# A change to a kernel

A Trainium2 kernel in raw Bass. Each change is traced through the code before it is run; then its result is given, and at the end why.

## The inputs

From the reference program:

~~~python
kernel_name = 'mk_cond_resid_d2_seqx_r2_b4e9fa'
~~~

The reference program's inputs, by name, type and shape:

~~~text
x: float32 [8, 512, 512]
cond_256: float32 [8, 128]
mask_SxS_bk1: bool [512, 512]
L0_cond_Wq: float32 [512, 512]
L0_cond_Wk: float32 [512, 512]
L0_cond_Wv: float32 [512, 512]
L0_cond_Wo: float32 [512, 512]
L0_cond_rms_scale: float32 [512]
L0_cond_Wc: float32 [1024, 128]
L0_cond_bc: float32 [1024]
L1_cond_q_right: float32 [4, 128]
L1_cond_spectral_gate: float32 [1, 1, 1, 128]
~~~

## The kernel

This version passes the check below. Parts that the changes do not touch are left out, as marked.

~~~python
from contextlib import ExitStack
import concourse.bass as bass
from concourse import mybir
ALU = mybir.AluOpType
ACT = mybir.ActivationFunctionType
AX_X = mybir.AxisListType.X
F32 = mybir.dt.float32
F32R = mybir.dt.float32r
BF16 = mybir.dt.bfloat16
U8 = mybir.dt.uint8
P = 128
B, S, E = 8, 512, 512
H, D = 16, 32
C = 128
KC = E // P
TC = S // P
HG = P // D
# ... lines 18 to 29 stand in the diff
def f32(ap):
# ... lines 31 to 54 stand in the diff
        def sem(name):
            return ctx.enter_context(nc.semaphore(name))
        x_raw = [raw[:, 0], raw[:, 1]]
        w_raw = [raw[:, 2], raw[:, 3]]
# ... lines 59 to 61 left out
        x_lo = sb("x_lo", [P, 2, KC, S], F32R)
        qk_hi = [late[:, j, :].bitcast(F32R) for j in range(4)]
        qk_lo = [late[:, 4 + j, :].bitcast(F32R) for j in range(4)]
        v_out = sb("v_out", [P, 4, E], F32)
# ... lines 66 to 73 stand in the diff
        nan_part = sb("nan_part", [P, 1], F32)
# ... lines 75 to 82 left out
        mod = sb("mod", [B, 2 * E], F32)
        quat = sb("quat", [P, 12, C], F32)
        square = sb("square", [P, 12, C], F32)
# ... lines 86 to 88 left out
        left = w_raw[0].rearrange("p k (i d) -> p k i d", i=4)
        right = w_raw[1].rearrange("p k (j d) -> p k j d", j=4)
        mod_ps = ctx.enter_context(nc.psum_tensor("mod_ps", [P, 3, 512], F32))
        loaded = sem("loaded")
# ... lines 93 to 107 left out
        v_stored = [sem(f"v_stored{i}") for i in range(4)]
# ... lines 109 to 115 stand in the diff
            def load_x(b, p):
                sp.dma_start(x_raw[p], xT[b].rearrange("(k p) t -> p k t", p=P)).then_inc(x_in[p], 16)
            def load_w(n):
                sp.dma_start(w_raw[n % 2], wT[W_ORDER[n]].rearrange("(k p) e -> p k e", p=P)).then_inc(w_in[n % 2], 16)
            for k in range(KC):
                sp.dma_start(w_raw[0][:, k], wT[W_ORDER[0]][k * P:(k + 1) * P, :]).then_inc(first_in[k], 16)
                sp.dma_start(x_raw[0][:, k], xT[0, k * P:(k + 1) * P, :]).then_inc(first_in[k], 16)
            load_w(1)
# ... lines 124 to 130 stand in the diff
            sp.dma_start(gate_b[:, :], gate.partition_broadcast(P)).then_inc(loaded, 16)
            sp.dma_start(wc[:, :], wcT).then_inc(loaded, 16)
            sp.dma_start(bc8[:, :], bc.partition_broadcast(B)).then_inc(loaded, 16)
            sp.dma_start(rms8[:, :], rms_scale.partition_broadcast(B)).then_inc(loaded, 16)
# ... lines 135 to 140 left out
            def store_qk(b, which, g):
                sp.wait_ge(qk_lo_ready, QKT * b + NG * which + g + 1)
                to = scr["qk"[which]][b * NG + g]
# ... lines 144 to 174 left out
        def _(act):
# ... lines 176 to 183 left out
            def batch(b, p, more, first=False):
# ... lines 185 to 192 left out
                for m in range(QKT):
# ... lines 194 to 196 left out
                    act.activation(qk_hi[m % 4], proj[:, m % 4, :], ACT.Copy,
                                   scale=QSCALE if m < NG else 1.0).then_inc(qk_hi_ready, 1)
# ... lines 199 to 212 left out
        def _(dve):
# ... lines 214 to 234 left out
            done = [0]
            def link(ins):
                done[0] += 1
                ins.then_inc(dve_step, 1)
# ... lines 239 to 245 stand in the diff
            link(dve.tensor_scalar(row_nan[:, :], row_nan[:, :], 0.0, None, ALU.mult))
            dve.tensor_reduce(nan_part[:, :], row_nan[:, :], AX_X, ALU.add).then_inc(nan_ready, 1)
            dve.wait_ge(sig_exp, 1)
            link(dve.tensor_scalar(c_sig[:, :], c_sig[:, :], 1.0, None, ALU.add))
            link(dve.reciprocal(c_sig[:, :], c_sig[:, :]))
            dve.tensor_tensor(c_silu[:, :], cT[:, :], c_sig[:, :], ALU.mult).then_inc(silu_ready, 1)
# ... lines 252 to 263 left out
        def _(pe):
            def passes(out, hi, lo, other_hi, other_lo, first=False):
                for k in range(KC):
# ... lines 267 to 270 left out
                    last = pe.matmul(out, lo(k), other_hi(k), start=False, stop=(k == KC - 1))
                last.then_inc(projected, 1)
            def batch(b, p, first=False):
                for c in range(VT):
# ... lines 275 to 279 left out
                    passes(proj[:, c, :], lambda k: x_hi[:, p, k, t], lambda k: x_lo[:, p, k, t],
                           lambda k: w_hi[2][:, k, :], lambda k: w_lo[2][:, k, :],
                           first=first and c == 0)
# ... lines 283 to 305 left out
        def _(pool):
            done = [0]
            def link(ins):
                done[0] += 1
                ins.then_inc(pool_step, 1)
                pool.wait_ge(pool_step, done[0])
# ... lines 312 to 343 left out
            for k in range(4):
                for j in range(4):
                    q, sign = by_right[k][j]
                    last = pool.tensor_scalar(right[:, k, j, :], quat[:, 8 + q, :], float(sign), 0.0, ALU.mult, ALU.add)
            link(last)
            for k in range(4):
                to = rot if k == 0 else term
                for j in range(4):
                    last = pool.tensor_tensor(to[:, j], left[:, k], right[:, k, j, :].unsqueeze(1).to_broadcast([P, 4, C]),
                                              ALU.mult)
                link(last)
                if k > 0:
                    link(pool.tensor_tensor(rot[:, :, :, :], rot[:, :, :, :], term[:, :, :, :], ALU.add))
# ... lines 357 to 363 stand in the diff
        def ps(name, shape):
# ... lines 365 to 382 stand in the diff
        x_s = late[:, 4:6, :]
        scaled = sb("scaled", [P, E])
        junk = sb("junk", [P, E], BF16)
# ... lines 386 to 390 left out
        tail_inv_rms = sb("tail_inv_rms", [P, TC])
# ... lines 392 to 414 stand in the diff
        scaled_ready = sem("scaled_ready")
# ... lines 416 to 437 stand in the diff
        tail_mean, tail_rstd = sem("tail_mean"), sem("tail_rstd")
        tail_shifted, tail_summed = sem("tail_shifted"), sem("tail_summed")
# ... lines 440 to 464 stand in the diff
                sp.dma_start(mod[:, b % 2], mod_scr[b].partition_broadcast(P)).then_inc(mod_in[b % 2], 16)
            def load_x(b, c):
                if TC * b + c >= 2:
                    sp.wait_ge(rotated, TC * b + c - 1)
                sp.dma_start(x_s[:, c % 2], x[b, c * P:(c + 1) * P, :]).then_inc(x_in[c % 2], 16)
# ... lines 470 to 502 stand in the diff
            for j in range(2):
                sp.wait_ge(stored[j], 16 * CHUNKS // 2)
            for c in range(TC):
# ... lines 506 to 644 stand in the diff
                    dve.wait_ge(mod_in[b % 2], 16 * (b // 2 + 1))
                dve.wait_ge(squared, m + 1)
                if m > 0:
                    dve.wait_ge(summed, m)
                dve.tensor_tensor(scaled[:, :], y_ps[:, :], mod[:, b % 2, E:], ALU.mult).then_inc(scaled_ready, 1)
            def residual(m):
                c = m % TC
                dve.wait_ge(scaled_ready, m + 1)
                dve.wait_ge(rstd_ready, m + 1)
# ... lines 654 to 694 stand in the diff
                dve.wait_ge(tail_mixed, i + 1)
                dve.tensor_tensor(tail_mix[:, 0:2, :], tail_mix[:, 0:2, :], tail_mix[:, 2:4, :],
                                  ALU.add).then_inc(tail_paired, 1)
                dve.wait_ge(tail_paired, i + 1)
# ... lines 699 to 718 stand in the diff
            for c in (2, 3):
# ... lines 720 to 738 stand in the diff
                if m > 0:
                    act.wait_ge(squared, m)
                if m >= 2:
# ... lines 742 to 776 stand in the diff
                if c == 0:
                    pool.wait_ge(mod_in[b % 2], 16 * (b // 2 + 1))
                pool.wait_ge(x_in[c % 2], 16 * (m // 2 + 1))
                pool.tensor_tensor(x_s[:, c % 2], x_s[:, c % 2], mod[:, b % 2, 0:E], ALU.add).then_inc(shifted, 1)
# ... lines 781 to 786 stand in the diff
                if m >= 2:
                    pool.wait_ge(summed, m - 1)
                pool.tensor_tensor(rstd[:, c % 2:c % 2 + 1], mean_sq[:, c % 2:c % 2 + 1], neg_half[:, :],
                                   ALU.pow).then_inc(rstd_ready, 1)
            def rotate(m):
                c = m % TC
                pool.wait_ge(summed, m + 1)
                if m >= 2:
                    pool.wait_ge(stored[c % 2], 16 * (m // 2))
                if m >= 1:
                    pool.wait_ge(rotated, m)
                rotation_products(pool, mix, x_s[:, c % 2]).then_inc(mixing, 1)
                pool.wait_ge(mixing, m + 1)
                pool.tensor_tensor(mix[:, 0:2, :], mix[:, 0:2, :], mix[:, 2:4, :], ALU.add).then_inc(paired, 1)
                pool.wait_ge(paired, m + 1)
# ... lines 802 to 811 stand in the diff
                    split(u - 1)
                if u > NG:
# ... lines 814 to 822 stand in the diff
                    pool.tensor_tensor(tail_x[c], tail_x[c], mod[:, 1, 0:E], ALU.add).then_inc(tail_shifted, 1)
                cols = slice(2 * pair, 2 * pair + 2)
                pool.wait_ge(tail_squared, 2 * pair + 2)
                pool.tensor_scalar(tail_mean_sq[:, cols], tail_sum_sq[:, cols], 1.0 / E, RMS_EPS,
                                   ALU.mult, ALU.add).then_inc(tail_mean, 1)
                pool.wait_ge(tail_mean, pair + 1)
# ... lines 829 to 842 stand in the diff
    with ExitStack() as ctx:
# ... lines 844 to 850 stand in the diff
            pass
# ... lines 852 to 860 stand in the diff
    from concourse.bass_utils import run_bass_kernel_spmd
    def laid(a):
        return np.ascontiguousarray(a)
    nc = bacc.Bacc("TRN2", target_bir_lowering=False, num_devices=1)
    x, cond = np.asarray(inputs["x"]), np.asarray(inputs["cond_256"])
    arrays = {
        "x": laid(x),
        "xT": laid(x.transpose(0, 2, 1)),
# ... lines 869 to 875 stand in the diff
        "woT": laid(np.asarray(inputs["L0_cond_Wo"]).T),
        "rms_scale": laid(inputs["L0_cond_rms_scale"]),
        "wcT": laid(np.asarray(inputs["L0_cond_Wc"]).T),
        "bc": laid(inputs["L0_cond_bc"]),
        "q_right": laid(np.asarray(inputs["L1_cond_q_right"]).reshape(-1)),
        "gate": laid(np.asarray(inputs["L1_cond_spectral_gate"]).reshape(-1)),
    }
# ... lines 883 to 889 stand in the diff
    return r.results[0]["out_0"]
~~~

## The check

Each version is built for the chip and then run in the instruction-level simulator with its race detector on. The run must end, and the outputs must be finite and agree with the reference within bounds. A version can fail by a data race, a semaphore race, a deadlock, NaN or inf, wrong values, a read of memory that it has not written, or a refusal by the build. The simulator fills memory that was never written with NaN and refuses most reads of bytes that still belong to an earlier tile.

## Change 1, to the kernel above

~~~diff
--- before.py
+++ after.py
@@ -18,12 +18,12 @@
 NG = H // HG
 U = B * NG
 TILES = TC * HG
-RB = 3
-RING, BANKS = 12, 3
-AHEAD, TURN_AFTER = 23, 18
-VALUE_AT, PROJECT_AT, SQUARE_AT = 3, 8, 15
-RESCALE_AT, SUMS_AT, VALUES_AT, RESIDUAL_AT = 5, 6, 7, 12
-PAIR_AT, TOTAL_AT = (1, 9), (12, 4)
+N = U * TILES
+RING, SLOTS = 12, HG + 1
+SCORE_AHEAD, MASK_AHEAD, EXP_AHEAD = 10, 6, 4
+VALUE_AT, SCALE_AT, PROJECT_AT = 2, 2, 3
+NORM_AT, INVERT_AT, RESCALE_AT, RESIDUAL_AT, SQUARE_AT = 4, 0, 1, 2, 0
+BURST, SKIPS = 4, (4, 9, 14)
 MASKED = 1e30
 QSCALE = -float(D) ** -0.5
 RMS_EPS, NORM_EPS = 1e-6, 1e-8
@@ -31,24 +31,21 @@
     return ap.bitcast(F32)
 class Rows:
     def __init__(self, nc, ctx, scr):
-        self.q = [ctx.enter_context(nc.sbuf_tensor(f"q_rows{i}", [P, HG, S], F32R)) for i in range(2)]
-        self.k = [ctx.enter_context(nc.sbuf_tensor(f"k_rows{i}", [P, HG, S], F32R)) for i in range(2)]
-        self.q_in = [ctx.enter_context(nc.semaphore(f"q_in{i}")) for i in range(RB)]
-        self.k_in = [ctx.enter_context(nc.semaphore(f"k_in{i}")) for i in range(RB)]
+        self.q = ctx.enter_context(nc.sbuf_tensor("q_rows", [P, 2, HG, S], F32R))
+        self.k = ctx.enter_context(nc.sbuf_tensor("k_rows", [P, 2, HG, S], F32R))
+        self.q_in = [ctx.enter_context(nc.semaphore(f"q_in{i}")) for i in range(2)]
+        self.k_in = [ctx.enter_context(nc.semaphore(f"k_in{i}")) for i in range(2)]
         self.scr = scr
-    def add_third(self, nc, ctx):
-        self.q.append(ctx.enter_context(nc.sbuf_tensor("q_rows2", [P, HG, S], F32R)))
-        self.k.append(ctx.enter_context(nc.sbuf_tensor("k_rows2", [P, HG, S], F32R)))
     def load(self, sp, u):
-        p = u % RB
-        for r in range(3):
+        p = u % 2
+        for r in range(4):
             rows = slice(r * D, (r + 1) * D)
-            sp.dma_start(f32(self.q[p][rows]),
+            sp.dma_start(f32(self.q[rows, p]),
                          self.scr["q"][u, r % 2].rearrange("(i d) t -> d i t", d=D)).then_inc(self.q_in[p], 16)
-            sp.dma_start(f32(self.k[p][rows]),
+            sp.dma_start(f32(self.k[rows, p]),
                          self.scr["k"][u, r // 2].rearrange("(i d) t -> d i t", d=D)).then_inc(self.k_in[p], 16)
-def projections(nc, xT, wT, scr, raw, rows, late, qk_stored, wo_hi, wo_lo, mask, maskT, condT, cond, wcT, bc, rms_scale,
-                q_right, gate, mod_scr, mask_bias, maskT_bias, rot, ident):
+def projections(nc, xT, wT, scr, raw, rows, late, qk_stored, wo_hi, wo_lo, mask, condT, cond, wcT, bc, rms_scale,
+                q_right, gate, mod_scr, mask_bias, rot, ident):
     with ExitStack() as ctx:
         def sb(name, shape, dt):
             return ctx.enter_context(nc.sbuf_tensor(name, shape, dt))
@@ -66,8 +63,6 @@
         proj = ctx.enter_context(nc.psum_tensor("proj", [P, 4, 512], F32))
         mask_words = sb("mask_words", [P, TC, S // 4], mybir.dt.int32)
         mask_u8 = mask_words[:, :, :].bitcast(U8)
-        maskT_words = sb("maskT_words", [P, TC, S // 4], mybir.dt.int32)
-        maskT_u8 = maskT_words[:, :, :].bitcast(U8)
         row_least = sb("row_least", [P, TC], F32)
         row_open = sb("row_open", [P, TC], F32)
         row_nan = sb("row_nan", [P, TC], F32)
@@ -109,7 +104,7 @@
         VT, QKT = TC, 2 * NG
         TASKS = VT + QKT
         W_ORDER = (2, 0, 1, 3)
-        LOADED = 16 * 9
+        LOADED = 16 * 8
         block = ctx.enter_context(nc.Block())
         @block.sync
         def _(sp):
@@ -124,7 +119,6 @@
             sp.wait_ge(first_lo, 2 * KC)
             load_w(2)
             sp.dma_start(mask_words[:, :, :], mask.rearrange("(c p) t -> p c t", p=P)).then_inc(loaded, 16)
-            sp.dma_start(maskT_words[:, :, :], maskT.rearrange("(c p) t -> p c t", p=P)).then_inc(loaded, 16)
             sp.dma_start(cT[:, :], condT).then_inc(loaded, 16)
             sp.dma_start(quat[:, 0:8, :], cond.partition_broadcast(P)).then_inc(loaded, 16)
             sp.dma_start(quat[:, 8:12, :], q_right.partition_broadcast(P)).then_inc(loaded, 16)
@@ -239,7 +233,6 @@
                 dve.wait_ge(dve_step, done[0])
             dve.wait_ge(loaded, LOADED)
             link(dve.tensor_scalar(mask_bias[:, :, :], mask_u8, MASKED, None, ALU.mult))
-            link(dve.tensor_scalar(maskT_bias[:, :, :], maskT_u8, MASKED, None, ALU.mult))
             link(dve.tensor_reduce(row_least[:, :], mask_bias[:, :, :], AX_X, ALU.min))
             link(dve.tensor_scalar(row_open[:, :], row_least[:, :], MASKED / 2, None, ALU.is_lt))
             link(dve.reciprocal(row_nan[:, :], row_open[:, :]))
@@ -357,7 +350,7 @@
             for i in range(4):
                 last = pool.tensor_scalar(rot[:, i, i, :], rot[:, i, i, :], 1.0, 1.0, ALU.mult, ALU.add)
             last.then_inc(rot_ready, 1)
-def attention(nc, x, scr, rows, late, qk_stored, mod_scr, out, mask_bias, maskT_bias, rot, ident, wo_hi, wo_lo):
+def attention(nc, x, scr, rows, late, qk_stored, mod_scr, out, mask_bias, rot, ident, wo_hi, wo_lo):
     with ExitStack() as ctx:
         def sb(name, shape, dt=F32):
             return ctx.enter_context(nc.sbuf_tensor(name, shape, dt))
@@ -365,18 +358,15 @@
             return ctx.enter_context(nc.psum_tensor(name, shape, F32))
         def sem(name):
             return ctx.enter_context(nc.semaphore(name))
-        rows.add_third(nc, ctx)
         v_sb = sb("v_sb", [P, 2, TC, E])
-        weights = sb("weights", [P, RING, S])
-        least = sb("least", [P, 2, TC, HG])
-        least_parts = sb("least_parts", [P, TC, P])
-        least_rows = sb("least_rows", [2 * HG, S])
-        pair_sum = sb("pair_sum", [P, HG, S])
-        ones = sb("ones", [P, D])
-        sums_T = sb("sums_T", [P, S // D, D])
-        inv = sb("inv", [P, S // D])
+        probs = sb("probs", [P, RING, S])
+        turned_probs = sb("turned_probs", [P, SLOTS, TC, S])
+        den = sb("den", [P, 2, HG, TC])
+        least = sb("least", [P, 2, TILES])
+        inv = sb("inv", [P, HG, TC])
+        inv_d = sb("inv_d", [P, TC, HG, D])
         inv_T = sb("inv_T", [P, S])
-        o_T = sb("o_T", [P, 2, S])
+        o_T = sb("o_T", [P, S])
         o_hi = sb("o_hi", [P, 2, NG, S], F32R)
         o_lo = sb("o_lo", [P, 2, NG, S], F32R)
         mod = sb("mod_b", [P, 2, 2 * E])
@@ -392,23 +382,20 @@
         neg_half = sb("minus_half", [P, 1])
         mix = late[:, 0:4, :]
         acc = late[:, 6:8, :]
-        row_ps = ps("row_ps", [P, 2, 512])
-        score_ps = ps("score_ps", [P, BANKS, 512])
+        score_ps = ps("score_ps", [P, 4, 512])
+        turn_ps = ps("turn_ps", [P, 2, 512])
         value_ps = ps("value_ps", [P, 512])
-        sum_ps = ps("sum_ps", [P, 512])
         y_ps = ps("y_ps", [P, 512])
         v_in = [sem(f"v_in{i}") for i in range(2)]
         mod_in = [sem(f"mod_in{i}") for i in range(2)]
         x_in = [sem(f"xc_in{i}") for i in range(2)]
         stored = [sem(f"stored{i}") for i in range(2)]
-        least_in = [sem(f"least_in{i}") for i in range(RB)]
-        consts_set, minus_set, banks_set = sem("consts_set"), sem("minus_set"), sem("banks_set")
-        row_filled, row_taken = sem("row_filled"), sem("row_taken")
-        hi_split, parts_ready = sem("hi_split"), sem("parts_ready")
-        mask_set, scored, exped = sem("mask_set"), sem("scored"), sem("exped")
-        valued, paired_up, totalled = sem("valued"), sem("paired_up"), sem("totalled")
-        sums_turned, inverted, inv_turned = sem("sums_turned"), sem("inverted"), sem("inv_turned")
-        o_scaled, o_hi_ready, o_ready = sem("o_scaled"), sem("o_hi_ready"), sem("o_ready")
+        scored, masked, exped, turned = sem("scored"), sem("masked"), sem("exped"), sem("turned")
+        out_act, out_dve = sem("out_act"), sem("out_dve")
+        inverted, spread = sem("inverted"), sem("spread")
+        scale_turned, scale_out = sem("scale_turned"), sem("scale_out")
+        valued, normed = sem("valued"), sem("normed")
+        o_hi_ready, o_ready = sem("o_hi_ready"), sem("o_ready")
         y_ready = sem("y_ready")
         squared = sem("squared")
         mean_ready, rstd_ready = sem("mean_ready"), sem("rstd_ready")
@@ -416,22 +403,34 @@
         shifted = sem("shifted")
         summed = sem("summed")
         half_set = sem("half_set")
+        passed = sem("passed")
         mixing = sem("mixing")
         paired = sem("paired")
         rotated = sem("rotated")
+        def place(n):
+            return n + (n + TILES - SCALE_AT) // TILES - 1
+        def scale_place(u):
+            return place(min(TILES * (u + 1) + SCALE_AT, N) - 1) + 1
+        AT = {place(n): n for n in range(N)}
+        def by_act(n):
+            return n % 2 == 1
+        def place_free(eng, at):
+            if at in AT and by_act(AT[at]):
+                eng.wait_ge(out_act, AT[at] // 2 + 1)
+            elif at in AT:
+                eng.wait_ge(out_dve, AT[at] // 2 + 1)
+            elif at >= 0:
+                eng.wait_ge(scale_out, (at + 1) // (TILES + 1))
+        def take_waits(eng):
+            eng.sem_inc(passed, 1)
         def rotation_products(eng, to, chunk):
             return eng.tensor_tensor(to.rearrange("p j (i d) -> p j i d", i=4), rot[:, :, :, :],
                                      chunk.rearrange("p (j d) -> p j d", j=4).unsqueeze(2).to_broadcast([P, 4, 4, C]),
                                      ALU.mult)
-        def row_place(n):
-            return n + max(0, (n - TURN_AFTER - 1 + TILES) // TILES)
-        def turn_place(u):
-            return min(TILES * u + TURN_AFTER + 1, TILES * U) + u
-        tail_scaled = [weights[:, c, :] for c in range(TC)]
-        tail_out = [weights[:, TC + c, :] for c in range(TC)]
-        tail_mix = weights[:, 2 * TC:3 * TC, :]
+        tail_scaled = [turned_probs[:, 0, c, :] for c in range(TC)]
+        tail_mix = probs[:, 0:TC, :]
+        tail_out = [probs[:, TC + c, :] for c in range(TC)]
         tail_x = [v_sb[:, 0, c, :] for c in range(TC)]
-        tail_y = [row_ps[:, 0, :], row_ps[:, 1, :], score_ps[:, 0, :], score_ps[:, 1, :]]
         tail_in = [sem(f"tail_in{c}") for c in range(TC)]
         tail_stored = [sem(f"tail_stored{c}") for c in range(TC)]
         tail_squared, tail_scaled_ready = sem("tail_squared"), sem("tail_scaled_ready")
@@ -440,25 +439,19 @@
         tail_mixed, tail_paired = sem("tail_mixed"), sem("tail_paired")
         dve_rotated = sem("dve_rotated")
         BY_POOL = 1
-        ROTATED = {0: 1, 2: 2, 3: 3}
+        ROTATED = {0: 2, 2: 3, 3: 4}
         CHUNKS = TC * (B - 1)
-        ALL_VALUED = TC * U
         block = ctx.enter_context(nc.Block())
         @block.sync
         def _(sp):
             def load_unit(u):
-                if u >= RB:
-                    sp.wait_ge(scored, TILES * (u - RB + 1))
+                if u >= 2:
+                    sp.wait_ge(scored, TILES * (u - 1))
                 rows.load(sp, u)
             def load_v(b):
                 if b >= 2:
-                    sp.wait_ge(valued, TC * NG * (b - 1))
+                    sp.wait_ge(valued, NG * (b - 1))
                 sp.dma_start(v_sb[:, b % 2], scr["v"][b].rearrange("c p e -> p c e")).then_inc(v_in[b % 2], 16)
-            def load_least(u):
-                sp.wait_ge(row_taken, turn_place(u) + 1)
-                for i in range(HG):
-                    sp.dma_start(f32(rows.q[u % RB][3 * D:3 * D + 2, i, :]),
-                                 least_rows[2 * i:2 * i + 2, :]).then_inc(least_in[u % RB], 16)
             def load_mod(b):
                 if b >= 2:
                     sp.wait_ge(summed, TC * (b - 1))
@@ -470,33 +463,30 @@
             def store(b, c):
                 sp.wait_ge(rotated, TC * b + c + 1)
                 sp.dma_start(out[b, c * P:(c + 1) * P, :], acc[:, c % 2]).then_inc(stored[c % 2], 16)
+            load_v(0)
             for j in range(4):
                 sp.wait_ge(qk_stored[j], 16 * 4 * B)
-            load_v(0)
-            load_unit(2)
-            load_least(0)
             for u in range(U):
                 b, g = u // NG, u % NG
-                if u + 2 < U and u > 0:
+                if u + 2 < U:
                     load_unit(u + 2)
+                if g == 0:
+                    load_mod(b)
                 if g == 1 and b + 1 < B:
                     load_v(b + 1)
-                if g == 0:
-                    load_mod(b)
-                if u + 1 < U:
-                    load_least(u + 1)
                 if u >= NG + 2:
                     store((u - NG - 2) // NG, (u - NG - 2) % NG)
                 if u >= NG:
                     load_x(b - 1, g)
-            sp.wait_ge(valued, TC * NG * (B - 1))
+            sp.wait_ge(valued, NG * (B - 1))
             for c in range(TC):
                 sp.dma_start(tail_x[c], x[B - 1, c * P:(c + 1) * P, :]).then_inc(tail_in[c], 16)
-            for c in (TC - 2, TC - 1):
-                store(B - 2, c)
+            store(B - 2, TC - 2)
+            sp.wait_ge(dve_rotated, 1)
+            sp.dma_start(out[B - 2, (TC - 1) * P:TC * P, :], acc[:, 1]).then_inc(stored[1], 16)
             for c in (0, 2, BY_POOL, 3):
                 if c == BY_POOL:
-                    sp.wait_ge(rotated, CHUNKS + 1)
+                    sp.wait_ge(rotated, CHUNKS)
                 else:
                     sp.wait_ge(dve_rotated, ROTATED[c])
                 sp.dma_start(out[B - 1, c * P:(c + 1) * P, :], tail_out[c]).then_inc(tail_stored[c], 16)
@@ -506,139 +496,103 @@
                 sp.wait_ge(tail_stored[c], 16)
         @block.tensor
         def _(pe):
-            def row_scores(n):
-                u, c, i = n // TILES, n % TILES // HG, n % HG
+            def score(n):
+                u, i, c = n // TILES, n % TILES // TC, n % TC
                 if n % TILES == 0:
-                    pe.wait_ge(rows.q_in[u % RB], 48 * (u // RB + 1))
-                    pe.wait_ge(rows.k_in[u % RB], 48 * (u // RB + 1))
-                if row_place(n) >= 2:
-                    pe.wait_ge(row_taken, row_place(n) - 1)
-                pe.matmul(row_ps[:, row_place(n) % 2, :], rows.q[u % RB][0:3 * D, i, c * P:(c + 1) * P],
-                          rows.k[u % RB][0:3 * D, i, :], start=True, stop=True).then_inc(row_filled, 1)
-            def turn_least(u):
-                pe.wait_ge(parts_ready, u + 1)
-                pe.wait_ge(row_taken, turn_place(u) - 1)
+                    pe.wait_ge(rows.q_in[u % 2], 64 * (u // 2 + 1))
+                    pe.wait_ge(rows.k_in[u % 2], 64 * (u // 2 + 1))
+                if n >= 4:
+                    pe.wait_ge(masked, n - 3)
+                pe.matmul(score_ps[:, n % 4, :], rows.q[:, u % 2, i, c * P:(c + 1) * P], rows.k[:, u % 2, i, :],
+                          start=True, stop=True).then_inc(scored, 1)
+            def turn(n):
+                pe.wait_ge(exped, n + 1)
+                place_free(pe, place(n) - 2)
+                for j in range(TC):
+                    last = pe.transpose(turn_ps[:, place(n) % 2, j * P:(j + 1) * P], probs[:, n % RING, j * P:(j + 1) * P],
+                                        ident[:, :])
+                last.then_inc(turned, 1)
+            def turn_scale(u):
+                pe.wait_ge(spread, u + 1)
+                place_free(pe, scale_place(u) - 2)
                 for c in range(TC):
-                    last = pe.transpose(row_ps[:, turn_place(u) % 2, c * P:(c + 1) * P], least_parts[:, c, :], ident[:, :])
-                last.then_inc(row_filled, 1)
-            def score(u, t):
-                j, i = t // HG, t % HG
-                if t == 0:
-                    pe.wait_ge(least_in[u % RB], 64 * (u // RB + 1))
-                    pe.wait_ge(minus_set, RB)
-                pe.wait_ge(mask_set, TILES * u + t + 1)
-                pe.matmul(score_ps[:, (TILES * u + t) % BANKS, :], rows.k[u % RB][0:3 * D + 2, i, j * P:(j + 1) * P],
-                          rows.q[u % RB][0:3 * D + 2, i, :], start=False, stop=True,
-                          skip_group_check=True).then_inc(scored, 1)
-            def value(u, j):
+                    last = pe.transpose(turn_ps[:, scale_place(u) % 2, c * P:(c + 1) * P],
+                                        inv_d[:, c].rearrange("p i d -> p (i d)"), ident[:, :])
+                last.then_inc(scale_turned, 1)
+            def values(u):
                 b, g = u // NG, u % NG
-                if g == 0 and j == 0:
+                if g == 0:
                     pe.wait_ge(v_in[b % 2], 16 * (b // 2 + 1))
-                pe.wait_ge(exped, TILES * u + HG * (j + 1))
-                if j == 0 and u > 0:
-                    pe.wait_ge(o_scaled, u)
-                for i in range(HG):
-                    h = HG * g + i
-                    last = pe.matmul(value_ps[i * D:(i + 1) * D, :], v_sb[:, b % 2, j, h * D:(h + 1) * D],
-                                     weights[:, (TILES * u + HG * j + i) % RING, :], start=(j == 0), stop=(j == TC - 1))
+                pe.wait_ge(out_act, TILES // 2 * (u + 1))
+                pe.wait_ge(out_dve, TILES // 2 * (u + 1))
+                if u > 0:
+                    pe.wait_ge(normed, u)
+                for j in range(TC):
+                    for i in range(HG):
+                        h = HG * g + i
+                        last = pe.matmul(value_ps[i * D:(i + 1) * D, :], v_sb[:, b % 2, j, h * D:(h + 1) * D],
+                                         turned_probs[:, (HG * u + i) % SLOTS, j, :], start=(j == 0), stop=(j == TC - 1))
                 last.then_inc(valued, 1)
-            def total(u, half):
-                pe.wait_ge(paired_up, 2 * u + half + 1)
-                if half == 0 and u > 0:
-                    pe.wait_ge(sums_turned, u)
-                for i in range(HG):
-                    last = pe.matmul(sum_ps[i * D:(i + 1) * D, :], ones[:, :], pair_sum[:, i, :],
-                                     start=(half == 0), stop=(half == 1))
-                last.then_inc(totalled, 1)
-            def project(m, part, to=None):
+            def project(m, part, y):
                 b, c = m // TC, m % TC
                 k, way = part // 3, part % 3
-                if part % 3 == 0:
+                if way == 0:
                     pe.wait_ge(o_ready, NG * b + k + 1)
-                if part == 0 and to is None and m > 0:
+                if part == 0 and 0 < m < CHUNKS:
                     pe.wait_ge(scaled_ready, m)
                 t = slice(c * P, (c + 1) * P)
                 left = o_lo if way == 2 else o_hi
                 right = wo_lo if way == 1 else wo_hi
-                last = pe.matmul(y_ps[:, :] if to is None else to, left[:, b % 2, k, t], right[:, k, :], start=(part == 0), stop=(part == 11))
+                last = pe.matmul(y, left[:, b % 2, k, t], right[:, k, :], start=(part == 0), stop=(part == 11))
                 if part == 11:
                     last.then_inc(y_ready, 1)
-            for k in range(BANKS):
-                last = pe.matmul(score_ps[:, k, :], wo_hi[:, 0, 0:P], wo_hi[:, 0, :], start=True, stop=True)
-            last.then_inc(banks_set, 1)
-            pe.wait_ge(consts_set, 2)
-            for n in range(AHEAD):
-                row_scores(n)
-                if n == TURN_AFTER:
-                    turn_least(0)
-            for u in range(U):
-                for t in range(TILES):
-                    n = TILES * u + t + AHEAD
-                    if n < TILES * U:
-                        row_scores(n)
-                    if n % TILES == TURN_AFTER % TILES and u + 1 < U:
-                        turn_least(u + 1)
-                    score(u, t)
-                    if t % HG == VALUE_AT and TILES * u + t >= HG + VALUE_AT:
-                        done = TILES * u + t - HG - VALUE_AT
-                        value(done // TILES, done % TILES // HG)
-                    if t == TOTAL_AT[1] and u > 0:
-                        total(u - 1, 1)
-                    if t == TOTAL_AT[0]:
-                        total(u, 0)
-                    if u >= NG and PROJECT_AT <= t < PROJECT_AT + 6:
-                        for part in (2 * (t - PROJECT_AT), 2 * (t - PROJECT_AT) + 1):
-                            project(u - NG, part)
-            value(U - 1, TC - 1)
-            total(U - 1, 1)
-            pe.wait_ge(exped, TILES * U)
-            for c in range(TC):
-                for part in range(12):
-                    project(CHUNKS + c, part, tail_y[c])
+            for n in range(SCORE_AHEAD):
+                score(n)
+            for n in range(N):
+                u, t = n // TILES, n % TILES
+                if t == VALUE_AT and u > 0:
+                    values(u - 1)
+                    turn_scale(u - 1)
+                if n + SCORE_AHEAD < N:
+                    score(n + SCORE_AHEAD)
+                if u >= NG and 0 <= t - PROJECT_AT < 12:
+                    project(u - NG, t - PROJECT_AT, y_ps[:, :])
+                turn(n)
+            values(U - 1)
+            turn_scale(U - 1)
+            for parts in (range(9), range(9, 12)):
+                for c in range(TC):
+                    for part in parts:
+                        project(CHUNKS + c, part, score_ps[:, c, :])
         @block.vector
         def _(dve):
-            def row_least(n):
-                u, c, i = n // TILES, n % TILES // HG, n % HG
-                dve.wait_ge(row_filled, row_place(n) + 1)
-                if n % TILES == 0 and u >= 2:
-                    dve.wait_ge(parts_ready, u - 1)
-                bank = row_ps[:, row_place(n) % 2, :]
-                dve.tensor_tensor_reduce(bank, bank, mask_bias[:, c, :], 1.0, 3e38, ALU.add, ALU.min,
-                                         least[:, u % 2, c, i:i + 1]).then_inc(row_taken, 1)
-            def split_least(u):
-                dve.wait_ge(row_taken, row_place(TILES * u + TILES - 1) + 1)
+            def mask(n):
+                c = n % TC
+                dve.wait_ge(scored, n + 1)
+                if n >= RING:
+                    dve.wait_ge(turned, n - RING + 1)
+                take_waits(dve)
+                dve.tensor_tensor_reduce(probs[:, n % RING, :], score_ps[:, n % 4, :], mask_bias[:, c, :], 1.0, 3e38,
+                                         ALU.add, ALU.min,
+                                         least[:, n // TILES % 2, n % TILES:n % TILES + 1]).then_inc(masked, 1)
+            def invert(u):
+                dve.wait_ge(exped, TILES * (u + 1))
                 if u > 0:
-                    dve.wait_ge(row_filled, turn_place(u - 1) + 1)
-                dve.tensor_copy(least_parts[:, :, 0:2 * HG:2].bitcast(F32R), least[:, u % 2]).then_inc(hi_split, 1)
-                dve.wait_ge(hi_split, u + 1)
-                dve.tensor_tensor(least_parts[:, :, 1:2 * HG:2].bitcast(F32R), least[:, u % 2],
-                                  least_parts[:, :, 0:2 * HG:2], ALU.subtract).then_inc(parts_ready, 1)
-            def take_rows(u):
-                dve.wait_ge(row_filled, turn_place(u) + 1)
+                    dve.wait_ge(spread, u)
+                dve.reciprocal(inv[:, :, :], den[:, u % 2]).then_inc(inverted, 1)
+            def move_out(n):
+                h = n // TC
+                dve.wait_ge(turned, n + 1)
+                if h >= SLOTS:
+                    dve.wait_ge(valued, (h - SLOTS) // HG + 1)
+                dve.tensor_copy(turned_probs[:, h % SLOTS, :, n % TC * P:(n % TC + 1) * P],
+                                turn_ps[:, place(n) % 2, :].rearrange("p (j t) -> p j t", j=TC)).then_inc(out_dve, 1)
+            def norm(u):
+                dve.wait_ge(valued, u + 1)
+                dve.wait_ge(scale_out, u + 1)
                 if u > 0:
-                    dve.wait_ge(least_in[(u - 1) % RB], 64 * ((u - 1) // RB + 1))
-                dve.tensor_copy(least_rows[:, :], row_ps[0:2 * HG, turn_place(u) % 2, :]).then_inc(row_taken, 1)
-            def turn_sums(u):
-                dve.wait_ge(totalled, 2 * (u + 1))
-                dve.transpose(sums_T[:, :, :].rearrange("p n d -> p (n d)"), sum_ps[:, :]).then_inc(sums_turned, 1)
-                dve.wait_ge(sums_turned, u + 1)
-                dve.reciprocal(inv[:, :], sums_T[:, :, 0]).then_inc(inverted, 1)
-            def pair_up(n):
-                dve.wait_ge(exped, 2 * HG * (n + 1))
-                if n > 0:
-                    dve.wait_ge(totalled, n)
-                first, second = 2 * HG * n % RING, (2 * HG * n + HG) % RING
-                dve.tensor_tensor(pair_sum[:, :, :], weights[:, first:first + HG, :], weights[:, second:second + HG, :],
-                                  ALU.add).then_inc(paired_up, 1)
-            def scale_values(u):
-                dve.wait_ge(valued, TC * (u + 1))
-                dve.wait_ge(inverted, u + 1)
-                dve.transpose(inv_T[:, :].rearrange("p (n d) -> p n d", d=D),
-                              inv[:, :].unsqueeze(2).to_broadcast([P, S // D, D])).then_inc(inv_turned, 1)
-                dve.wait_ge(inv_turned, u + 1)
-                if u >= 2:
-                    dve.wait_ge(o_ready, u - 1)
-                dve.tensor_tensor(o_T[:, u % 2], value_ps[:, :], inv_T[:, :], ALU.mult).then_inc(o_scaled, 1)
+                    dve.wait_ge(o_ready, u)
+                dve.tensor_tensor(o_T[:, :], value_ps[:, :], inv_T[:, :], ALU.mult).then_inc(normed, 1)
             def rescale(m):
                 b = m // TC
                 if m % TC == 0:
@@ -654,41 +608,32 @@
                 dve.wait_ge(shifted, m + 1)
                 dve.scalar_tensor_tensor(x_s[:, c % 2], scaled[:, :], rstd[:, c % 2:c % 2 + 1], x_s[:, c % 2],
                                          ALU.mult, ALU.add).then_inc(summed, 1)
-            dve.memset(ones[:, :], 1.0).then_inc(consts_set, 1)
-            dve.memset(least_parts[:, :, :], 0.0).then_inc(consts_set, 1)
-            dve.wait_ge(consts_set, 2)
-            for n in range(AHEAD):
-                row_least(n)
-                if n == TILES - 1:
-                    split_least(0)
-                if n == TURN_AFTER:
-                    take_rows(0)
-            for u in range(U):
-                for t in range(TILES):
-                    n = TILES * u + t + AHEAD
-                    if n < TILES * U:
-                        row_least(n)
-                    if n % TILES == TILES - 1 and u + 1 < U:
-                        split_least(n // TILES)
-                    if n % TILES == TURN_AFTER % TILES and u + 1 < U:
-                        take_rows(u + 1)
-                    if t in PAIR_AT and TILES * u + t > TILES // 2:
-                        pair_up(2 * u + PAIR_AT.index(t) - 1)
-                    if t == RESCALE_AT and u > NG:
-                        rescale(u - NG - 1)
-                    if t == SUMS_AT and u > 0:
-                        turn_sums(u - 1)
-                    if t == VALUES_AT and u > 0:
-                        scale_values(u - 1)
-                    if t == RESIDUAL_AT and u > NG:
-                        residual(u - NG - 1)
-            pair_up(2 * U - 1)
+            done = 0
+            for n in range(MASK_AHEAD):
+                mask(n)
+            done = MASK_AHEAD
+            for n in range(N):
+                u, t = n // TILES, n % TILES
+                if t == INVERT_AT and u > 0:
+                    invert(u - 1)
+                for _ in range(BURST if t == VALUE_AT else 0 if t in SKIPS else 1):
+                    if done < N:
+                        mask(done)
+                    done += 1
+                if t == RESCALE_AT and u > NG:
+                    rescale(u - NG - 1)
+                if t == RESIDUAL_AT and u > NG:
+                    residual(u - NG - 1)
+                if t == NORM_AT and u > 0:
+                    norm(u - 1)
+                if not by_act(n - 1) and n > 0:
+                    move_out(n - 1)
+            invert(U - 1)
             rescale(CHUNKS - 1)
-            turn_sums(U - 1)
-            scale_values(U - 1)
             residual(CHUNKS - 1)
+            norm(U - 1)
             def rotate(i, chunk, to):
-                dve.wait_ge(valued, ALL_VALUED)
+                dve.wait_ge(turned, N)
                 if i > 0:
                     dve.wait_ge(dve_rotated, i)
                 rotation_products(dve, tail_mix, chunk).then_inc(tail_mixed, 1)
@@ -699,20 +644,24 @@
                 dve.tensor_tensor(to, tail_mix[:, 0, :], tail_mix[:, 1, :], ALU.add).then_inc(dve_rotated, 1)
             def tail_rescale(c):
                 dve.wait_ge(tail_squared, c + 1)
-                dve.tensor_tensor(tail_scaled[c], tail_y[c], mod[:, 1, E:], ALU.mult).then_inc(tail_scaled_ready, 1)
+                dve.tensor_tensor(tail_scaled[c], score_ps[:, c, :], mod[:, 1, E:], ALU.mult).then_inc(tail_scaled_ready, 1)
             def tail_residual(c):
                 dve.wait_ge(tail_rstd, c // 2 + 1)
                 dve.wait_ge(tail_shifted, c + 1)
                 dve.scalar_tensor_tensor(tail_x[c], tail_scaled[c], tail_inv_rms[:, c:c + 1], tail_x[c],
                                          ALU.mult, ALU.add).then_inc(tail_summed, 1)
+            dve.wait_ge(summed, CHUNKS)
+            dve.wait_ge(stored[1], 16 * (CHUNKS // 2 - 1))
+            rotate(0, x_s[:, 1], acc[:, 1])
             dve.wait_ge(mod_in[1], 16 * (B // 2))
+            dve.wait_ge(valued, U)
             for c in (0, 1):
                 tail_rescale(c)
             dve.wait_ge(tail_scaled_ready, 2)
             for c in (1, 0):
                 tail_residual(c)
             dve.wait_ge(tail_summed, 2)
-            rotate(0, tail_x[0], tail_out[0])
+            rotate(1, tail_x[0], tail_out[0])
             for c in (2, 3):
                 tail_rescale(c)
             dve.wait_ge(tail_scaled_ready, 4)
@@ -720,19 +669,30 @@
                 tail_residual(c)
             dve.wait_ge(tail_summed, 4)
             for c in (2, 3):
-                rotate(c - 1, tail_x[c], tail_out[c])
+                rotate(c, tail_x[c], tail_out[c])
         @block.scalar
         def _(act):
-            def set_mask(n):
-                if n >= BANKS:
-                    act.wait_ge(exped, n - BANKS + 1)
-                act.activation(score_ps[:, n % BANKS, :], maskT_bias[:, n % TILES // HG, :], ACT.Copy).then_inc(mask_set, 1)
             def exp(n):
-                act.wait_ge(scored, n + 1)
-                if n >= RING:
-                    act.wait_ge(valued, (n - RING) // HG + 1)
-                    act.wait_ge(paired_up, (n - RING) // (2 * HG) + 1)
-                act.activation(weights[:, n % RING, :], score_ps[:, n % BANKS, :], ACT.Exp, scale=-1.0).then_inc(exped, 1)
+                u, i, c = n // TILES, n % TILES // TC, n % TC
+                act.wait_ge(masked, n + 1)
+                if n % TILES == 0 and u >= 2:
+                    act.wait_ge(inverted, u - 1)
+                act.activation(probs[:, n % RING, :], probs[:, n % RING, :], ACT.Exp,
+                               bias=least[:, u % 2, n % TILES:n % TILES + 1], scale=-1.0,
+                               accum_out=den[:, u % 2, i, c:c + 1]).then_inc(exped, 1)
+            def move_out(n):
+                h = n // TC
+                act.wait_ge(turned, n + 1)
+                if h >= SLOTS:
+                    act.wait_ge(valued, (h - SLOTS) // HG + 1)
+                act.activation(turned_probs[:, h % SLOTS, :, n % TC * P:(n % TC + 1) * P],
+                               turn_ps[:, place(n) % 2, :].rearrange("p (j t) -> p j t", j=TC),
+                               ACT.Copy).then_inc(out_act, 1)
+            def move_scale(u):
+                act.wait_ge(scale_turned, u + 1)
+                if u > 0:
+                    act.wait_ge(normed, u)
+                act.activation(inv_T[:, :], turn_ps[:, scale_place(u) % 2, :], ACT.Copy).then_inc(scale_out, 1)
             def square(m):
                 c = m % TC
                 act.wait_ge(y_ready, m + 1)
@@ -742,35 +702,49 @@
                     act.wait_ge(mean_ready, m - 1)
                 act.activation(junk[:, :], y_ps[:, :], ACT.Square,
                                accum_out=sum_sq[:, c % 2:c % 2 + 1]).then_inc(squared, 1)
-            act.wait_ge(banks_set, 1)
-            for n in range(BANKS):
-                set_mask(n)
-            for u in range(U):
-                for t in range(TILES):
-                    n = TILES * u + t
-                    exp(n)
-                    if n >= 1 and n + BANKS - 1 < TILES * U:
-                        set_mask(n + BANKS - 1)
-                    if t == SQUARE_AT and u >= NG:
-                        square(u - NG)
+            for n in range(EXP_AHEAD):
+                exp(n)
+            done = EXP_AHEAD
+            for n in range(N):
+                u, t = n // TILES, n % TILES
+                for _ in range(BURST if t == VALUE_AT else 0 if t in SKIPS else 1):
+                    if done < N:
+                        exp(done)
+                    done += 1
+                if t == SQUARE_AT and u > NG:
+                    square(u - NG - 1)
+                if t == SCALE_AT and u > 0:
+                    move_scale(u - 1)
+                if by_act(n - 1) and n > 0:
+                    move_out(n - 1)
+            move_out(N - 1)
+            square(CHUNKS - 1)
+            move_scale(U - 1)
             for c in range(TC):
                 act.wait_ge(y_ready, CHUNKS + c + 1)
                 if c == 0:
                     act.wait_ge(squared, CHUNKS)
                 else:
                     act.wait_ge(tail_squared, c)
-                act.activation(junk[:, :], tail_y[c], ACT.Square,
+                act.activation(junk[:, :], score_ps[:, c, :], ACT.Square,
                                accum_out=tail_sum_sq[:, c:c + 1]).then_inc(tail_squared, 1)
         @block.gpsimd
         def _(pool):
+            def spread_inverse(u):
+                pool.wait_ge(inverted, u + 1)
+                if u > 0:
+                    pool.wait_ge(scale_turned, u)
+                pool.tensor_copy(inv_d[:, :, :, :], inv[:, :, :].rearrange("p i c -> p c i").unsqueeze(3)
+                                 .to_broadcast([P, TC, HG, D])).then_inc(spread, 1)
             def split(u):
                 b, g = u // NG, u % NG
                 if g == 0 and b >= 2:
                     pool.wait_ge(y_ready, TC * (b - 1))
-                pool.wait_ge(o_scaled, u + 1)
-                pool.tensor_copy(o_hi[:, b % 2, g, :], o_T[:, u % 2]).then_inc(o_hi_ready, 1)
+                pool.wait_ge(normed, u + 1)
+                take_waits(pool)
+                pool.tensor_copy(o_hi[:, b % 2, g, :], o_T[:, :]).then_inc(o_hi_ready, 1)
                 pool.wait_ge(o_hi_ready, u + 1)
-                pool.tensor_tensor(o_lo[:, b % 2, g, :], o_T[:, u % 2], f32(o_hi[:, b % 2, g, :]),
+                pool.tensor_tensor(o_lo[:, b % 2, g, :], o_T[:, :], f32(o_hi[:, b % 2, g, :]),
                                    ALU.subtract).then_inc(o_ready, 1)
             def shift(m):
                 b, c = m // TC, m % TC
@@ -781,6 +755,7 @@
             def rms(m):
                 c = m % TC
                 pool.wait_ge(squared, m + 1)
+                take_waits(pool)
                 pool.tensor_scalar(mean_sq[:, c % 2:c % 2 + 1], sum_sq[:, c % 2:c % 2 + 1], 1.0 / E, RMS_EPS,
                                    ALU.mult, ALU.add).then_inc(mean_ready, 1)
                 pool.wait_ge(mean_ready, m + 1)
@@ -802,10 +777,9 @@
                 pool.tensor_tensor(acc[:, c % 2], mix[:, 0, :], mix[:, 1, :], ALU.add).then_inc(rotated, 1)
             pool.memset(neg_half[:, :], -0.5).then_inc(half_set, 1)
             pool.wait_ge(half_set, 1)
-            for i in range(RB):
-                pool.memset(f32(rows.k[i][3 * D:3 * D + 2, :, :]), -1.0).then_inc(minus_set, 1)
-                pool.wait_ge(minus_set, i + 1)
             for u in range(U):
+                if u > 0:
+                    spread_inverse(u - 1)
                 if u > NG:
                     rms(u - NG - 1)
                 if u > 0:
@@ -814,9 +788,9 @@
                     rotate(u - NG - 1)
                 if u >= NG:
                     shift(u - NG)
+            spread_inverse(U - 1)
             rms(CHUNKS - 1)
             split(U - 1)
-            rotate(CHUNKS - 1)
             for pair in range(2):
                 for c in (2 * pair, 2 * pair + 1):
                     pool.wait_ge(tail_in[c], 16)
@@ -829,14 +803,14 @@
                 pool.tensor_tensor(tail_inv_rms[:, cols], tail_mean_sq[:, cols],
                                    neg_half[:, :].to_broadcast([P, 2]), ALU.pow).then_inc(tail_rstd, 1)
             pool.wait_ge(tail_summed, 1)
-            pool.wait_ge(rotated, CHUNKS)
+            pool.wait_ge(rotated, CHUNKS - 1)
             rotation_products(pool, mix, tail_x[BY_POOL]).then_inc(mixing, 1)
-            pool.wait_ge(mixing, CHUNKS + 1)
+            pool.wait_ge(mixing, CHUNKS)
             pool.tensor_tensor(mix[:, 0:2, :], mix[:, 0:2, :], mix[:, 2:4, :], ALU.add).then_inc(paired, 1)
-            pool.wait_ge(paired, CHUNKS + 1)
-            pool.wait_ge(valued, ALL_VALUED)
+            pool.wait_ge(paired, CHUNKS)
+            pool.wait_ge(turned, N)
             pool.tensor_tensor(tail_out[BY_POOL], mix[:, 0, :], mix[:, 1, :], ALU.add).then_inc(rotated, 1)
-def program(nc, x, xT, cond, condT, mask, maskT, wT, rms_scale, wcT, bc, q_right, gate, out):
+def program(nc, x, xT, cond, condT, mask, wT, rms_scale, wcT, bc, q_right, gate, out):
     scr = {n: nc.dram_tensor(f"{n}_scratch", (B * NG, 2, P, S), F32, kind="Internal").ap() for n in "qk"}
     scr["v"] = nc.dram_tensor("v_scratch", (B, TC, P, E), F32, kind="Internal").ap()
     mod_scr = nc.dram_tensor("mod_scratch", (B, 2 * E), F32, kind="Internal").ap()
@@ -844,7 +818,6 @@
         wo_hi = ctx.enter_context(nc.sbuf_tensor("wo_hi", [P, KC, E], F32R))
         wo_lo = ctx.enter_context(nc.sbuf_tensor("wo_lo", [P, KC, E], F32R))
         mask_bias = ctx.enter_context(nc.sbuf_tensor("mask_bias", [P, TC, S], BF16))
-        maskT_bias = ctx.enter_context(nc.sbuf_tensor("maskT_bias", [P, TC, S], BF16))
         rot = ctx.enter_context(nc.sbuf_tensor("rot", [P, 4, 4, C], F32))
         ident = ctx.enter_context(nc.sbuf_tensor("ident", [P, P], F32))
         with nc.sbuf_tensor("raw", [P, 4, KC, S], F32) as raw:
@@ -852,9 +825,9 @@
         rows = Rows(nc, ctx, scr)
         late = ctx.enter_context(nc.sbuf_tensor("late", [P, 8, 512], F32))
         qk_stored = [ctx.enter_context(nc.semaphore(f"qk_stored{i}")) for i in range(4)]
-        projections(nc, xT, wT, scr, raw, rows, late, qk_stored, wo_hi, wo_lo, mask, maskT, condT, cond, wcT, bc,
-                    rms_scale, q_right, gate, mod_scr, mask_bias, maskT_bias, rot, ident)
-        attention(nc, x, scr, rows, late, qk_stored, mod_scr, out, mask_bias, maskT_bias, rot, ident, wo_hi, wo_lo)
+        projections(nc, xT, wT, scr, raw, rows, late, qk_stored, wo_hi, wo_lo, mask, condT, cond, wcT, bc, rms_scale,
+                    q_right, gate, mod_scr, mask_bias, rot, ident)
+        attention(nc, x, scr, rows, late, qk_stored, mod_scr, out, mask_bias, rot, ident, wo_hi, wo_lo)
 def kernel(**inputs):
     import numpy as np
     import concourse.bacc as bacc
@@ -869,7 +842,6 @@
         "cond": laid(cond.reshape(-1)),
         "condT": laid(cond.T),
         "mask": laid(np.asarray(inputs["mask_SxS_bk1"]).view(np.int32)),
-        "maskT": laid(laid(np.asarray(inputs["mask_SxS_bk1"]).T).view(np.int32)),
         "wqT": laid(np.asarray(inputs["L0_cond_Wq"]).T),
         "wkT": laid(np.asarray(inputs["L0_cond_Wk"]).T),
         "wvT": laid(np.asarray(inputs["L0_cond_Wv"]).T),
@@ -883,7 +855,7 @@
     dram = {n: nc.dram_tensor(f"in_{n}", a.shape, mybir.dt.from_np(a.dtype), kind="ExternalInput").ap()
             for n, a in arrays.items()}
     out = nc.dram_tensor("out_0", (B, S, E), F32, kind="ExternalOutput").ap()
-    program(nc, dram["x"], dram["xT"], dram["cond"], dram["condT"], dram["mask"], dram["maskT"],
+    program(nc, dram["x"], dram["xT"], dram["cond"], dram["condT"], dram["mask"],
             [dram["wqT"], dram["wkT"], dram["wvT"], dram["woT"]], dram["rms_scale"], dram["wcT"], dram["bc"],
             dram["q_right"], dram["gate"], out)
     r = run_bass_kernel_spmd(nc, [{f"in_{n}": a for n, a in arrays.items()}], core_ids=[0])
~~~

### Trace

1. The diff, hunk by hunk.
- Constants: `N = U * TILES` = 512, `RING` 12, `SLOTS` 5, new schedule offsets.
- `Rows`: one `q_rows` and one `k_rows` of `[P, 2, HG, S]`, two slots, four row groups.
- `projections`: `maskT` goes; `LOADED` becomes 16*8.
- `attention` buffers: `probs`, `turned_probs`, `den`, `least`, `inv`, `inv_d`, single `o_T`; PSUM `score_ps` 4, `turn_ps` 2, `value_ps` 1, `y_ps` 1.
- Semaphores and helpers: `place`, `AT`, `place_free`, `passed`; tail aliases move.
- SP: unit loads by two, `load_v(0)` moved up, chunk 27 stored after `dve_rotated`.
- PE: `score`, `turn`, `turn_scale`, `values`, tail `project` into `score_ps`.
- DVE, ACT, Pool: row softmax, moves out, `spread_inverse`, counters. Host: `maskT` removed.

2. Loads. `loaded` receives mask, cT, quat twice, gate_b, wc, bc8, rms8: 8 DMAs, matching 16*8. Each unit makes four DMAs per `q_in`: 64, matching `64 * (u // 2 + 1)`. All 128 partitions are filled (rows 0 to 127), so the full-height matmul reads no unwritten row. Pairs r%2 and r//2 give all four hi/lo products. Units 0 and 1 must come from `projections`, in left-out lines; the old loads also began at unit 2. Refill: `scored >= 16*(u-1)` ends unit u-2.

3. Space. Kept tensors: 16384 (wo) + 4096 + 8192 + 512 + 32768 (rows) + 16384 (late) = 78336. Attention: v_sb 16384, probs 24576, turned_probs 40960, den/least/inv 320, inv_d, inv_T, o_T 6144, o_hi and o_lo 32768, mod 8192, scaled 2048, junk 1024 = 132416. Total 210752 against 208 KiB = 212992, the Trainium skill's SBUF figure less descriptor scratch. About 2 KiB remain for a few columns of at most 16 bytes each. It fits, tightly. PSUM is 4+2+1+1 = 8 banks.

4. Places. `place(0)` = 0 + 14//16 - 1 = -1, `place(1)` = 0, `place(2)` = 2, `place(17)` = 17, `place(18)` = 19; `scale_place(0)` = 18, then 35. `(at+1)//17` at 18 gives 1 and at 35 gives 2, so the scale waits match. Last: `place(511)` = 542, scale 543, which waits place 541 = tile 510, `out_dve >= 256`.

5. Does `turn(3)` overwrite bank 1 before tile 0 has left it? Place 3 looks at place 1, absent from `AT`, so it waits `scale_out >= 0`, which is nothing. Tile 0 sits at place -1, bank 1, read by DVE `move_out(0)`. PE issues `score(13)` before `turn(3)`, and that waits `masked >= 10`. DVE issues masks 0 to 7, then `move_out(0)` at n=1, then masks 8 to 11. Thus the tenth mask completes after `move_out(0)` on a queue that the PSUM page calls strict FIFO. Closed by `pe.wait_ge(masked, n - 3)`. Place 2 waits `out_act >= 1`, tile 1, directly.

6. Rings. `mask(n)` rewrites probs slot n%12 after `turned >= n-11`, which is `turn(n-12)`. `score(n)` reuses its bank after `mask(n-4)`. Slot of `turned_probs`: head 5 (tile 20) waits `valued >= 1`, head 8 reuses head 3 with 1, head 9 reuses head 4 with 2. `den` is guarded by `inverted >= u-1`, `least` through the `turned` chain, since the transpose follows `exp`. `inv` waits `spread`, `inv_d` waits `scale_turned`, `inv_T` waits `normed`, `o_T` waits `o_ready`. All close.

7. Is there a cycle at t = 2? Take n = 18. PE enters `values(0)`: `out_act` and `out_dve` of 8, met by ACT at n=16 and DVE at n=15. `turn_scale(0)` needs `spread` 1; DVE inverted at n=16 on `exped >= 16`, with ACT already four or more ahead. `place_free` at 16 needs `out_dve >= 9`, DVE at n=17. Meanwhile DVE's burst masks 24 to 27 need `scored >= 28` (`score(27)`, PE n=17) and `turned >= 16`. ACT's burst ends at exp 25, needing mask 25. Then `move_scale(0)` and DVE `norm(0)` at n=20 follow. `mask(28)` waits `score(28)`, issued after `turn_scale(0)`. No cycle. A unit emits 4+12 = 16 masks, 16 exps.

8. Later units. At u=8, SP waits `scored >= 144`, reached by PE at n=133; then `load_mod(2)` waits `summed >= 4`, DVE `residual(3)` at t=2, whose `shift(3)` ran in Pool's u=7. Pool puts `spread_inverse` first, so PE never waits on that unit's x load. `project(u-4)` part 0 at t=3 waits `scaled_ready` from DVE t=1, whose square ran at ACT t=0. Part 9 at u=4 waits `o_ready >= 4`, from `norm(3)` at t=4 and Pool's split. `load_v(2)` at u=5 waits `valued >= 4`. Nothing stalls.

9. Values. Rows are queries with `mask_bias[:, c, :]`, and q carries -scale, so minimum plus `Exp(-value + least)` is the shifted softmax. `turned_probs` holds key by query; `inv_d` is laid `(i d)` and its transpose matches the partitions of `value_ps`. The four heads accumulate in different quadrants, so the PSUM page's zero regions do not meet. Each DVE instruction takes at most one PSUM tensor; Pool touches SBUF only.

10. `load_v(0)` now precedes the `qk_stored` waits. Those semaphores count only the q and k stores; the v completion wait belongs to `projections`, left out. No printed line makes a race here.

11. Tail. Pool rotates 0 to 26, `rotated` 27, and its tail rotation makes 28, matching SP's `CHUNKS`. DVE rotates chunk 27 after `stored[1] >= 208`, thirteen odd stores (1 to 25). Then counts 2, 3, 4 match `ROTATED`. `stored` reaches 14*16 on both. `tail_mix` and `tail_out` lie in probs after `turned >= N`; `tail_scaled` uses slot 0, last read by `values(31)` and guarded by `valued >= U`. `tail_x` is v slot 0, free at `valued >= 28`. Tail projections overwrite `score_ps` after `turn(511)` has waited for exp 511, hence mask 511. Part 9 needs `o_ready` 32; `norm(31)` needs `project(27)`, ended at u=31, and `move_scale(31)`, both issued earlier. Four open groups lie in four banks.

12. `passed` is incremented by DVE and Pool, and no printed line waits on it, so no wait can be met ambiguously.

13. No fault was found. The riskiest access is `turn(3)` into bank 1, closed indirectly by `pe.wait_ge(masked, n - 3)` in `score(13)`. Remaining doubt: the 2 KiB space margin and left-out lines. Forecast: it passes.

Verdict before the run: it passes the check (chance of passing: 83 in 100).

### Result

The version passed the check.

## Why change 1 passed

A near version deadlocked:

~~~text
DeadlockException: Deadlock detected!
simulate(): machine quiescent with 40 timeline(s) still parked — deadlock:
  core 0 I-10846: parked on SemWait { wait: SyncWait { sync_type: semaphore, id: 157, ant_name: Some("scale_out"), wait_mode: sem_ge_imm, wait_value: Some(32), wait_reg: None }, receive_overhead_ns: 11 }
  core 0 I-12919: parked on SemWait { wait: SyncWait { sync_type: semaphore, id: 156, ant_name: Some("scale_turned"), wait_mode: sem_ge_imm, wait_value: Some(32), wait_reg: None }, receive_overhead_ns: 4 }
[cut]
~~~

From that version to this one:

~~~diff
--- before.py
+++ after.py
@@ -411,5 +411,5 @@
             return n + (n + TILES - SCALE_AT) // TILES - 1
         def scale_place(u):
-            return place(TILES * (u + 1) + SCALE_AT - 1) + 1
+            return place(min(TILES * (u + 1) + SCALE_AT, N) - 1) + 1
         AT = {place(n): n for n in range(N)}
         def by_act(n):
~~~

The easiest place to break was the last `turn_scale`, for unit 31. `return place(min(TILES * (u + 1) + SCALE_AT, N) - 1) + 1` caps the tile number at `N` = 512. So `scale_place(31)` is `place(511) + 1` = 542 + 1 = 543, and `place_free(pe, 541)` finds tile 510 in `AT`. Tile 510 is even, so the wait is `out_dve >= 256`, met by DVE's `move_out(510)`.

The near version has no `min`. It computes `place(513) + 1` = 545 and looks at place 543. Only tiles up to 511 are in `AT`, whose last place is 542, so the `elif at >= 0` branch applies: `scale_out >= (543 + 1) // 17` = 32. That count comes only from `move_scale(31)`, which first waits `scale_turned >= 32`, which the blocked `turn_scale(31)` would give.

The lines of the message shown are waits at these two counts: `scale_out` at 32 and `scale_turned` at 32. The message names no engine. In the code only ACT's `move_scale(31)` waits for `scale_turned` at 32; `scale_out` at 32 is waited for both by PE in `turn_scale(31)` and by DVE in `norm(31)`, so the first line may be either, and DVE's wait hangs on the same missing increment. The deciding rule, that a wait must not depend on the waiter's own later increment, comes from the code and the message.

On a chip. No chip run of this version is shown, and a pass in the simulator leaves that open.

The trace in hindsight. The forecast was right. Step 4 decided it: "scale 543, which waits place 541 = tile 510, `out_dve >= 256`" is the wait that differs from the near version, although the trace did not single out the `min` and its last step named `turn(3)` as the riskiest access. The pass settles the space doubt of step 3 (210752 bytes of about 208 KiB, about 2 KiB left before the small columns) and, for the simulator only, the race doubt of step 10. Steps 2 and 10 rested on left-out lines: the loads of units 0 and 1, and the completion of the v stores.

To carry over. When a schedule interleaves an extra step at a fixed offset into the next unit, compute the last unit's slot number by hand: past the final tile, a lookup that misses can turn into a wait on the step's own result.
